# Transformer decoder layer: self-attention, cross-attention and routed experts

A Trainium2 kernel in raw Bass, and a series of changes to it. Each change is traced through the code, then its result is given.

The kernel runs one decoder layer over NT = 8 tiles of 128 tokens: masked self-attention, cross-attention and a layer of eight routed experts, each after a layer norm. PE does matmuls and transposes into the eight PSUM banks, DVE does reductions and elementwise work, ACT does exponentials, the third normalisation and most copies out of PSUM, Pool does inverse deviations, softmax scaling and the scatter, and SP issues most DMAs. Cross-attention is a software pipeline: PE and ACT walk steps 2 to 12 and DVE calls `step_work(step)`, with each stage at a fixed lag behind the step. In it `st_e2(t)` accumulates the residual stream of tile t in `x2_ps(t)`, bank 3 or 5; `ln3_sums(t)` and then `x2_copy(t)` read it, and `norm3`, `st_f2`, `choose` and `counts` turn it into expert choices. All order between engines comes from counted semaphores, including the order between two reads of one PSUM bank.

## The inputs

The reference program's inputs, by name, type and shape:

~~~text
x: float32 [2, 512, 128]
ctx_768: float32 [2, 32, 96]
L0_attn_W_attn: float32 [128, 384]
L0_attn_b_attn: float32 [384]
L0_attn_W_proj: float32 [128, 128]
L0_attn_b_proj: float32 [128]
L0_xattn_Wq: float32 [128, 1024]
L0_xattn_Wk: float32 [96, 1024]
L0_xattn_Wv: float32 [96, 1024]
L0_xattn_Wo: float32 [1024, 128]
L0_xattn_bo: float32 [128]
L0_ffn_router_w: float32 [8, 128]
L0_ffn_gate_w: float32 [8, 352, 128]
L0_ffn_up_w: float32 [8, 352, 128]
L0_ffn_down_w: float32 [8, 128, 352]
~~~

## The kernel

This version passes the check below. Parts that the changes do not touch are left out, as marked.

~~~python
from contextlib import ExitStack
import concourse.bass as bass
from concourse import mybir
F32 = mybir.dt.float32
BF16 = mybir.dt.bfloat16
I32 = mybir.dt.int32
ALU = mybir.AluOpType
ACT = mybir.ActivationFunctionType
AX = mybir.AxisListType
P = 128
B, T, D = 2, 512, 128
QT = T // P
NT = B * QT
H, DH = 16, 8
GH = 4
NG = B * H // GH
GPB = H // GH
SC = 9 * DH
MP = 2
SA = SC + MP
VW = 32
CT, CW = 32, 96
XH, XD = 16, 64
XC = XH * XD // P
XS = XH * CT
E, I = 8, 352
IC = 3
IR = I - 2 * P
PW = 2 * D + 1
RR = 32
STRIPS = P // RR
NU = (NT * P + E * (RR - 1)) // RR
NS = -(-NU // STRIPS)
READS = ((0, 1), (1, 3), (3, 6), (6, NS))
FILLS = 5
WARM_AGAIN = 3
WARM_LATER = 11
WARM = 12
YB = 4
EPS = 1e-5
LN3_LAG = 4
TA = 5
ROUND = float(1 << 23)
UNITS = 12
KU = 2 * QT
CONST_W = 3 * P + NS * STRIPS + E + NT
def max_units():
    units = []
    for qt in reversed(range(QT)):
        heads = {3: 1, 2: 1, 1: 2, 0: 2}[qt]
        units += [(qt, j, heads) for j in range(0, GH, heads)]
    return units
def decoder_layer(nc, x, ctx_t, w_attn, b_attn_qk, b_attn_v, w_proj, b_proj, wq_t, wk, wv, wo, bo,
                  router_t, gate_up, down, consts, out):
    units = max_units()
    assert len(units) == UNITS
    with ExitStack() as ctx:
        def sb(name, shape, dt=F32):
            return ctx.enter_context(nc.sbuf_tensor(name, shape, dt))
        def sem(name):
            return ctx.enter_context(nc.semaphore(name))
        q_parts_dram = nc.dram_tensor("q_parts_dram", (B, 3, DH, H, T), BF16, kind="Internal").ap()
        k_parts_dram = nc.dram_tensor("k_parts_dram", (B, 5, DH, H, T), BF16, kind="Internal").ap()
        routed_dram = nc.dram_tensor("routed_dram", (NS * P, PW), F32, kind="Internal").ap()
        cst = sb("cst", [P, CONST_W])
        ident = cst[:, 0:P]
        o0 = 3 * P
        unit_index = cst[:, o0:o0 + NS * STRIPS]
# ... lines 69 to 153 left out
        shift = sb("shift", [P, E])
        beyond = sb("beyond", [P, NT - TA, E])
        slot_e = sb("slot_e", [P, NT, E])
        slot_f = sb("slot_f", [P, NT])
# ... lines 158 to 168 left out
        ps = ctx.enter_context(nc.psum_tensor("ps", [P, 8, T], F32))
        names = """x0_in x1_in warm_ready ln1_sums w_attn_in bias_in const_in ctx_in wkv_in wqo_in proj_in xbias_in
            router_in experts_in const_ready ones_ready dve_chain pool_chain ln1_stats rstd1
            xn_ready xn_tr xn_t_ready qk_mm v_mm v_ready full_ready hi_ready rest_ready mid_ready
            low_ready parts_out0 parts_out1 stack0_first stack0_in stack1_first stack1_in ones_in
            kt_mm kt_read vt_mm vt_read kv_blk_zero a_mm a_read bm_mm bm_read unit_ready unit_read
            mparts_ready m_tr m_t_ready m_rows_even m_rows_odd st_ready exp_done masked pv_done
            o_copied o_tr attn_ready attn_tr attn_t_ready x1_mm x1_ready ln2_stats xn2_ready xn2_tr
            xn2_t_ready xs_mm ln2_sums ln3_sums xmax_ready xsum_ready xsub_ready xexp_done
            xinv_ready xp_ready xp_tr xp_t_ready x2_mm x2_ready ln3_stats xn3_ready xn3_tr
            xn3_t_ready logits_mm chosen_ready counts_mm slot_ready experts_known zero_ready
            zero_out scattered routed_in0 routed_in1 routed_in2 routed_in3 routed_tr routed_t_ready
            gate_mm up_mm silu_done hidden_ready hidden_tr hidden_t_ready y_mm y_ready out_done0
            out_done1 out_done2 out_done3 units_counted beyond_found old_slots beyond_chosen
            shift_known units_placed unit_batch_known bm_ready rstd2 rstd3 vg_ready xb_ready
            gate_up_copied down_copied last_down_copied""".split()
        s = {n: sem(n) for n in names}
        block = ctx.enter_context(nc.Block())
        def bank(n):
            return ps[:, n, :]
        def logits(lo, hi):
            return bank(7 if lo < TA else 1)[:, lo * E:hi * E]
        S_BANK = (0, 1)
        ST_BANK = (2, 4)
        O_BANK = 6
        MISC = 7
        def x2_ps(t):
            return bank(5 if t % 2 else 3)[:, 0:P]
        PREP_BANK = (0, 6)
        def tile_offsets(engine, which, n, most):
            registers = [engine.alloc_register(f"offset{which}_{n}_{j}") for j in range(STRIPS)]
            engine.load(registers, unit_expert[0:1, which, STRIPS * n:STRIPS * (n + 1)])
            return [engine.snap(reg, donate=True, min_val=0, max_val=most) for reg in registers]
        @block.sync
        def _(sp):
            sp.dma_start(x_sb[:, 0:QT, :], x[0].rearrange("(t p) d -> p t d", p=P)).then_inc(s["x0_in"], 16)
            sp.dma_start(cst[:], consts).then_inc(s["const_in"], 16)
            sp.dma_start(w_attn_sb[:], w_attn).then_inc(s["w_attn_in"], 16)
            sp.dma_start(x_sb[:, QT:NT, :], x[1].rearrange("(t p) d -> p t d", p=P)).then_inc(s["x1_in"], 16)
            sp.dma_start(ctx_sb[:], ctx_t).then_inc(s["ctx_in"], 16)
            sp.dma_start(wk_sb, wk).then_inc(s["wkv_in"], 16)
            sp.dma_start(wv_sb, wv).then_inc(s["wkv_in"], 16)
            sp.dma_start(wq_sb, wq_t.rearrange("(c p) d -> p c d", p=P)).then_inc(s["wqo_in"], 16)
            sp.dma_start(wo_sb, wo.rearrange("(c p) d -> p c d", p=P)).then_inc(s["wqo_in"], 16)
            def max_rows(i):
                sp.wait_ge(s["m_t_ready"], i + 1)
                for c in range(MP):
                    sp.dma_start(qs[SC + c:SC + c + 1, GH * i:GH * (i + 1), :],
                                 m_t[GH * c:GH * (c + 1), :]).then_inc(s["m_rows_odd" if i % 2 else "m_rows_even"], 16)
            for b in range(B):
                out_sem = s[f"parts_out{b}"]
                for p, ready in enumerate(("hi_ready", "mid_ready", "low_ready")):
                    for w, dst in ((0, q_parts_dram), (1, k_parts_dram)):
                        sp.wait_ge(s[ready], 2 * b + w + 1)
                        if w == 1 and p < 2:
                            sp.dma_start(dst[b, p:p + 4:3].rearrange("c d h t -> (d h) c t"),
                                         part[:, w, p, b, :].unsqueeze(1).to_broadcast([P, 2, T])).then_inc(out_sem, 16)
                        else:
                            sp.dma_start(dst[b, p], part[:, w, p, b, :]).then_inc(out_sem, 16)
                sp.wait_ge(out_sem, 16 * 6)
# ... lines 229 to 256 left out
        def _(act):
            def copy(dst, src):
                return nc.scalar.activation(dst, src, ACT.Copy)
            act.dma_start(b_qk_sb[:], b_attn_qk).then_inc(s["bias_in"], 16)
# ... lines 261 to 263 left out
            def transposed(b):
                act.wait_ge(s["xn_tr"], b + 1)
                copy(xn_t[:, b, :], bank(b)).then_inc(s["xn_t_ready"], 1)
            def qk_parts(b):
                act.wait_ge(s["bias_in"], 32)
# ... lines 269 to 275 left out
                for w in range(2):
                    act.wait_ge(s["rest_ready"], 2 * b + w + 1)
                    copy(part[:, w, 1, b, :], rest[:, w, b, :]).then_inc(s["mid_ready"], 1)
            def context(w, product, read, blk):
                act.wait_ge(s["kv_blk_zero"], 2)
                act.wait_ge(s[product], 1)
                for half in range(2):
                    rows = slice(64 * half, 64 * half + 64)
                    copy(blk[rows, :, :, half, :], ps[rows, 4 + w, :].rearrange("p (c b j) -> p c b j", c=XC, b=B))\
                        .then_inc(s[read], 1)
# ... lines 286 to 298 left out
            for n in range(2):
                act.wait_ge(s["a_mm"], n + 1)
                copy(a_sb[:, :, n * 256:(n + 1) * 256].rearrange("p b (c j) -> p b c j", c=4),
                     ps[:, 2 + n, :].rearrange("p (c b j) -> p b c j", c=4, b=B)).then_inc(s["a_read"], 1)
            def o_copy(i):
                act.wait_ge(s["pv_done"], QT * (i + 1))
                if i >= 1:
                    act.wait_ge(s["o_tr"], i)
                copy(o_sb[:, :], bank(O_BANK)).then_inc(s["o_copied"], 1)
            def m_copy(i):
                act.wait_ge(s["m_tr"], i + 1)
                if i >= 1:
                    act.wait_ge(s["m_rows_even" if i % 2 else "m_rows_odd"], 16 * MP * ((i - 1) // 2 + 1))
                copy(m_t[:, :], bank(MISC)[0:MP * GH, 0:T // 2].bitcast(BF16)).then_inc(s["m_t_ready"], 1)
            def exps(i, kt):
                for pair in range(2):
                    u = KU * i + 2 * kt + pair
                    act.wait_ge(s["st_ready"], u + 1)
                    if i >= 1:
                        act.wait_ge(s["pv_done"], QT * (i - 1) + kt + 1)
                    bk = ST_BANK[pair]
                    nc.scalar.activation(probs[:, kt, 2 * pair:2 * pair + 2, kt * P:T],
                                         ps[:, bk:bk + 2, kt * P:T], ACT.Exp,
                                         scale=float(DH) ** -0.5).then_inc(s["exp_done"], 1)
            m_copy(0)
            act.wait_ge(s["bm_mm"], 1)
            copy(bm_sb[:].rearrange("p b c d -> p (b c d)"),
                 ps[:, 4:6, :].rearrange("p a n -> p (a n)")).then_inc(s["bm_read"], 1)
            for i in range(NG):
                exps(i, 0)
                if i >= 1:
                    o_copy(i - 1)
                if i + 1 < NG:
                    m_copy(i + 1)
                for kt in range(1, QT):
                    exps(i, kt)
            o_copy(NG - 1)
            def x2_copy(t):
                act.wait_ge(s["ln3_sums"], t + 1)
                copy(x2[:, t, :], x2_ps(t)).then_inc(s["x2_ready"], 1)
            def norm3(t):
                act.wait_ge(s["rstd3"], t + 1)
                act.wait_ge(s["x2_ready"], t + 1)
                nc.scalar.activation(xn3[:, t, :], x2[:, t, :], ACT.Identity, scale=rstd3[:, t:t + 1],
                                     bias=shift3[:, t:t + 1]).then_inc(s["xn3_ready"], 1)
            def st_d(t):
                act.wait_ge(s["xsub_ready"], t + 1)
                nc.scalar.activation(xe[:, t % 2, :], xe[:, t % 2, :], ACT.Exp,
                                     scale=float(XD) ** -0.5).then_inc(s["xexp_done"], 1)
            def st_e(t):
                act.wait_ge(s["xp_tr"], t + 1)
                if t >= 2:
                    act.wait_ge(s["x2_mm"], t - 1)
                copy(xp_t[:, t % 2, :], bank(4)).then_inc(s["xp_t_ready"], 1)
            def st_f(t):
                act.wait_ge(s["xn3_tr"], t + 1)
                if t >= 1:
                    act.wait_ge(s["logits_mm"], t)
                copy(xn3_t[:], bank(2)[:, 0:P]).then_inc(s["xn3_t_ready"], 1)
            for step in range(2, NT + 5):
                late = step >= NT + 2
                for fn, lag in ((x2_copy, 4), (st_d, 2), (st_e, 3), (norm3, 5), (st_f, 5)) if late else \
                        ((st_d, 2), (norm3, 5), (st_e, 3), (x2_copy, 4), (st_f, 5)):
                    if 0 <= step - lag < NT:
                        fn(step - lag)
                if step == 2:
                    act.wait_ge(s["attn_tr"], 2)
                    act.wait_ge(s["x1_mm"], 1)
                    copy(attn_t[:], bank(PREP_BANK[1])).then_inc(s["attn_t_ready"], 1)
                if step == QT:
                    act.wait_ge(s["xn2_tr"], 2)
                    copy(xn2_t[:, 1, :], bank(PREP_BANK[1])).then_inc(s["xn2_t_ready"], 1)
            def mx_a(n):
                act.wait_ge(s["routed_tr"], n + 1)
                if n >= 2:
                    act.wait_ge(s["up_mm"], n - 1)
                copy(routed_t[:, n % 2, :], bank(0)[:, 0:P]).then_inc(s["routed_t_ready"], 1)
            def mx_b(n):
                act.wait_ge(s["gate_mm"], n + 1)
                if n >= 2:
                    act.wait_ge(s["hidden_ready"], n - 1)
                nc.scalar.activation(act_gate[:, n % 2, :], bank(1 + n % 2)[:, 0:I], ACT.Silu)\
                    .then_inc(s["silu_done"], 1)
            def mx_c(n):
                act.wait_ge(s["hidden_tr"], n + 1)
                if n >= 2:
                    act.wait_ge(s["y_mm"], n - 1)
                copy(hidden_t[:, n % 2, 0:2, :], bank(5)[:, 0:2 * P].rearrange("p (c q) -> p c q", c=2))
                copy(hidden_t[0:IR, n % 2, 2, :], bank(5)[0:IR, 2 * P:3 * P]).then_inc(s["hidden_t_ready"], 1)
            def copy_down(n):
                if n >= 2:
                    act.wait_ge(s["y_mm"], n - 1)
                offs = tile_offsets(act, 1, n, (E - 1) * IC * D)
                for j, off in list(enumerate(offs))[1:STRIPS - 1]:
                    copy(down_unit[:, n % 2, j - 1, :], down_sb[:, bass.ds(off, IC * D)])\
                        .then_inc(s["down_copied"], 1)
            nc.scalar.activation(warm_act[:], warm[:, 0:1], ACT.Silu)
# ... lines 396 to 399 left out
            for step in range(NS + 4):
                for fn, lag in ((mx_a, 0), (mx_b, 1), (mx_c, 2)):
                    if 0 <= step - lag < NS:
                        fn(step - lag)
                if 2 <= step - 2 < NS:
                    copy_down(step - 2)
        @block.gpsimd
        def _(pool):
# ... lines 408 to 414 left out
            def link(ins):
                chain[0] += 1
                ins.then_inc(s["pool_chain"], 1)
                pool.wait_ge(s["pool_chain"], chain[0])
            def inv_std(ln, b):
                pool.wait_ge(s[f"ln{ln + 1}_stats"], QT * (b + 1))
                tiles = slice(b * QT, (b + 1) * QT)
                link(nc.gpsimd.tensor_scalar(var_eps[:, ln, tiles], mv[:, ln, tiles, 1], EPS, None, ALU.add))
                nc.gpsimd.tensor_tensor(rstd[:, ln, tiles], var_eps[:, ln, tiles], neg_half[:, tiles], ALU.pow)\
                    .then_inc(s[f"rstd{ln + 1}"], 1)
# ... lines 425 to 437 left out
            nc.gpsimd.tensor_tensor(first_head, first_head, bo_sb[0:CT, :].unsqueeze(1).to_broadcast([CT, B, D]),
                                    ALU.add).then_inc(s["bm_ready"], 1)
            pool.wait_ge(s["v_ready"], B)
            for i in range(NG):
# ... lines 442 to 455 left out
            def inv_std3(t):
                pool.wait_ge(s["ln3_stats"], t + 1)
                link(nc.gpsimd.tensor_scalar(var3[:, t:t + 1], mv[:, 2, t, 1:2], EPS, None, ALU.add))
                nc.gpsimd.tensor_scalar(neg_mean[:, t:t + 1], mv[:, 2, t, 0:1], -1.0, None, ALU.mult)
                link(nc.gpsimd.tensor_tensor(rstd3[:, t:t + 1], var3[:, t:t + 1], neg_half[:, 0:1], ALU.pow))
                nc.gpsimd.tensor_tensor(shift3[:, t:t + 1], neg_mean[:, t:t + 1], rstd3[:, t:t + 1], ALU.mult)\
                    .then_inc(s["rstd3"], 1)
            def probabilities(t):
                pool.wait_ge(s["xinv_ready"], t + 1)
                if t >= 2:
                    pool.wait_ge(s["xp_tr"], t - 1)
                nc.gpsimd.tensor_tensor(xp[:, t % 2, :].rearrange("p (h j) -> p h j", h=XH),
                                        xe[:, t % 2, :].rearrange("p (h j) -> p h j", h=XH),
                                        xs_sum[:, t % 2, :].unsqueeze(2).to_broadcast([P, XH, CT]), ALU.mult)\
                    .then_inc(s["xp_ready"], 1)
# ... lines 471 to 478 left out
            for t in range(NT):
                pool.wait_ge(s["xn3_ready"], t + 1)
                pool.wait_ge(s["x2_ready"], t + 1)
                pool.wait_ge(s["slot_ready"], 1 if t < TA else 2)
                nc.gpsimd.indirect_dma_start(routed_dram, bass.IndirectOffsetOnAxis(ap=slot[:, t:t + 1], axis=0),
                                             row[:, t, :], None).then_inc(s["scattered"], 16)
# ... lines 485 to 494 left out
        def _(dve):
            chain = [0]
            def link(ins):
                chain[0] += 1
                ins.then_inc(s["dve_chain"], 1)
                dve.wait_ge(s["dve_chain"], chain[0])
            v = nc.vector
            for b in range(B):
                dve.wait_ge(s[f"x{b}_in"], 16)
                for t in range(b * QT, (b + 1) * QT):
                    v.bn_stats(stat[:, 0, t, :], x_sb[:, t, :]).then_inc(s["ln1_sums"], 1)
                for t in range(b * QT, (b + 1) * QT):
                    dve.wait_ge(s["ln1_sums"], t + 1)
                    v.bn_aggr(mv[:, 0, t, :], stat[:, 0, t, :]).then_inc(s["ln1_stats"], 1)
                if b == 0:
                    v.memset(ones_bf[:], 1.0)
# ... lines 511 to 521 left out
            for b in range(B):
# ... lines 523 to 536 left out
                v.tensor_tensor(v_sb[:, b * QT:(b + 1) * QT, :, :].rearrange("p t h d -> p t (h d)"),
                                ps[:, 6 + b, :].rearrange("p (t n) -> p t n", t=QT),
                                b_v_sb[:, :].unsqueeze(1).to_broadcast([P, QT, D]), ALU.add)\
                    .then_inc(s["v_ready"], 1)
            def maxima(i, lo, hi):
                if lo == 0 and i >= 2:
                    dve.wait_ge(s["mparts_ready"], i - 1)
# ... lines 544 to 550 left out
            def max_parts(i):
                dve.wait_ge(s["unit_read"], UNITS * (i + 1))
                if i >= 1:
                    dve.wait_ge(s["m_tr"], i)
                hi, low = mparts[:, :, 0, :], mparts[:, :, 1, :]
                link(v.tensor_scalar(hi, mx[:, i % 2], -1.0, None, ALU.mult))
                v.scalar_tensor_tensor(out=low, in0=mx[:, i % 2], scalar=-1.0, in1=hi, op0=ALU.mult,
                                       op1=ALU.subtract).then_inc(s["mparts_ready"], 1)
            def attn_out(i):
                dve.wait_ge(s["o_tr"], i + 1)
                o = bank(MISC).rearrange("p (t h w) -> p t h w", t=QT, h=GH)
                link(v.reciprocal(den[:], o[:, :, :, DH]))
                b, g = i // GPB, i % GPB
                v.tensor_tensor(attn[:, b * QT:(b + 1) * QT, GH * g:GH * (g + 1), :], o[:, :, :, 0:DH],
                                den[:].unsqueeze(3).to_broadcast([P, QT, GH, DH]), ALU.mult)\
                    .then_inc(s["attn_ready"], 1)
# ... lines 567 to 569 left out
            def x1_add(b):
                dve.wait_ge(s["x1_mm"], b + 1)
                dve.wait_ge(s["xb_ready"], 1)
                tiles = slice(b * QT, (b + 1) * QT)
                v.tensor_tensor(x1[:, tiles, :], bank(PREP_BANK[b] + 1).rearrange("p (t d) -> p t d", t=QT),
                                xb[:, tiles, :], ALU.add).then_inc(s["x1_ready"], 1)
            def ln2_sums(b):
                dve.wait_ge(s["x1_ready"], b + 1)
                for t in range(b * QT, (b + 1) * QT):
                    v.bn_stats(stat[:, 1, t, :], x1[:, t, :]).then_inc(s["ln2_sums"], 1)
            def ln2_stats(b):
                for t in range(b * QT, (b + 1) * QT):
                    dve.wait_ge(s["ln2_sums"], t + 1)
                    v.bn_aggr(mv[:, 1, t, :], stat[:, 1, t, :]).then_inc(s["ln2_stats"], 1)
            def norm2(b):
                dve.wait_ge(s["rstd2"], b + 1)
                dve.wait_ge(s["ln2_stats"], QT * (b + 1))
                if b >= 1:
                    dve.wait_ge(s["xn2_tr"], b)
                for t in range(b * QT, (b + 1) * QT):
                    v.tensor_scalar(xn2[:, t % QT, :], x1[:, t, :], mv[:, 1, t, 0:1], rstd[:, 1, t:t + 1],
                                    ALU.subtract, ALU.mult).then_inc(s["xn2_ready"], 1)
            for i in range(NG):
# ... lines 593 to 610 left out
            def heads(ap):
                return ap.rearrange("p (h j) -> p h j", h=XH)
            def over_keys(ap):
                return ap.unsqueeze(2).to_broadcast([P, XH, CT])
            def xmax(t):
                dve.wait_ge(s["xs_mm"], t + 1)
                v.tensor_reduce(xm[:, t % 2, :], heads(bank(t % 2)), AX.X, ALU.max).then_inc(s["xmax_ready"], 1)
            def xsub(t):
                dve.wait_ge(s["xmax_ready"], t + 1)
                if t >= 2:
                    dve.wait_ge(s["xp_ready"], t - 1)
                v.tensor_tensor(heads(xe[:, t % 2, :]), heads(bank(t % 2)), over_keys(xm[:, t % 2, :]),
                                ALU.subtract).then_inc(s["xsub_ready"], 1)
            def xsum(t):
                dve.wait_ge(s["xexp_done"], t + 1)
                v.tensor_reduce(xs_sum[:, t % 2, :], heads(xe[:, t % 2, :]), AX.X, ALU.add).then_inc(s["xsum_ready"], 1)
            def xinv(t):
                dve.wait_ge(s["xsum_ready"], t + 1)
                v.reciprocal(xs_sum[:, t % 2, :], xs_sum[:, t % 2, :]).then_inc(s["xinv_ready"], 1)
            def ln3_sums(t):
                dve.wait_ge(s["x2_mm"], t + 1)
                v.bn_stats(stat[:, 2, t, :], x2_ps(t)).then_inc(s["ln3_sums"], 1)
            def ln3_stats(t):
                dve.wait_ge(s["ln3_sums"], t + 1)
                v.bn_aggr(mv[:, 2, t, :], stat[:, 2, t, :]).then_inc(s["ln3_stats"], 1)
            xmax(0)
            xsub(0)
            attn_out(NG - 1)
            def step_work(step):
                for fn, lag in ((xsub, 2), (xmax, 1), (xsum, 2), (ln3_sums, 4), (xinv, 2), (ln3_stats, 4)):
                    if 0 <= step - lag < NT and (step, fn) != (2, xsub):
                        fn(step - lag)
                    if (step, fn) == (3, xmax):
                        x1_add(1)
                        ln2_sums(1)
                        ln2_stats(1)
                    if (step, fn) == (4, xmax):
                        norm2(1)
            def choose(batch, lo, hi):
                dve.wait_ge(s["logits_mm"], hi)
                n = hi - lo
                lg = logits(lo, hi).rearrange("p (t e) -> p t e", t=n)
                link(v.tensor_reduce(logit_max[:, lo:hi], lg, AX.X, ALU.max))
                if n <= 2:
                    for t in range(lo, hi):
                        ranked = v.scalar_tensor_tensor(out=first[:, t], in0=lg[:, t - lo], scalar=logit_max[:, t:t + 1],
                                                        in1=first_rank, op0=ALU.is_equal, op1=ALU.mult)
                    link(ranked)
                else:
                    link(v.tensor_tensor(first[:, lo:hi], lg, logit_max[:, lo:hi].unsqueeze(2).to_broadcast([P, n, E]),
                                         ALU.is_equal))
                    link(v.tensor_tensor(first[:, lo:hi], first[:, lo:hi],
                                         first_rank.unsqueeze(1).to_broadcast([P, n, E]), ALU.mult))
                link(v.tensor_reduce(first_max[:, lo:hi], first[:, lo:hi], AX.X, ALU.max))
                v.tensor_tensor(chosen_bf[:, lo:hi], first[:, lo:hi],
                                first_max[:, lo:hi].unsqueeze(2).to_broadcast([P, n, E]), ALU.is_equal)\
                    .then_inc(s["chosen_ready"], 1)
            def counted(batch, n):
                c = bank(6 + batch)
                return c[:, 0:E], c[:, E:E + n * E].rearrange("p (t e) -> p t e", t=n)
            def over_t(ap, n):
                return ap.unsqueeze(1).to_broadcast([P, n, E])
            def slots_first():
                dve.wait_ge(s["counts_mm"], 1)
                dve.wait_ge(s["chosen_ready"], 1)
                count, rank = counted(0, TA)
                link(v.tensor_scalar(units_so_far[:, 0], count, (RR - 1) / (2.0 * RR), ROUND, ALU.add, ALU.add))
                link(v.tensor_scalar(units_new[:, 0], units_so_far[:, 0], ROUND, None, ALU.subtract))
                link(v.tensor_tensor_scan(units_end[:, 1:1 + E], units_new[:, 0], zeros_e[:], 0.0, ALU.add, ALU.add))
                start = units_end[:, 0:E]
                link(v.scalar_tensor_tensor(out=slot_e[:, 0:TA], in0=over_t(start, TA), scalar=float(RR), in1=rank,
                                            op0=ALU.mult, op1=ALU.add))
                link(v.tensor_tensor(slot_e[:, 0:TA], slot_e[:, 0:TA], chosen_bf[:, 0:TA], ALU.mult))
                link(v.tensor_reduce(slot_f[:, 0:TA], slot_e[:, 0:TA], AX.X, ALU.add))
                v.tensor_copy(slot[:, 0:TA], slot_f[:, 0:TA]).then_inc(s["slot_ready"], 1)
                link(v.tensor_tensor(old_end[:], start, units_new[:, 0], ALU.add))
            def slots_second():
# ... lines 688 to 699 left out
                v.tensor_tensor_scan(units_end[:, 1 + E:1 + 2 * E], units_new[:, 1], zeros_e[:], units_end[:, E:E + 1],
                                     ALU.add, ALU.add).then_inc(s["units_placed"], 1)
                v.scalar_tensor_tensor(out=slot_e[:, tiles], in0=over_t(old_start, n), scalar=float(RR), in1=rank,
                                       op0=ALU.mult, op1=ALU.add).then_inc(s["old_slots"], 1)
                dve.wait_ge(s["beyond_found"], 1)
                v.tensor_tensor(beyond[:], beyond[:], chosen_bf[:, tiles], ALU.mult).then_inc(s["beyond_chosen"], 1)
# ... lines 706 to 737 left out
            def mx_b(n):
                dve.wait_ge(s["silu_done"], n + 1)
                dve.wait_ge(s["up_mm"], n + 1)
                if n >= 2:
                    dve.wait_ge(s["hidden_tr"], n - 1)
                v.tensor_tensor(hidden[:, n % 2, :], bank(3 + n % 2)[:, 0:I], act_gate[:, n % 2, :], ALU.mult)\
                    .then_inc(s["hidden_ready"], 1)
            def mx_d(n):
                dve.wait_ge(s["y_mm"], n + 1)
                for c, (n0, _) in enumerate(READS):
                    if n == n0:
                        dve.wait_ge(s[f"routed_in{c}"], 16)
                if n >= YB:
                    dve.wait_ge(s[f"out_done{n % YB}"], 16 * (n // YB))
                v.tensor_tensor(y_sb[:, n % YB, :], bank(6 + n % 2)[:, 0:D], routed[:, n, D:2 * D], ALU.add)\
                    .then_inc(s["y_ready"], 1)
            def copy_last_down(n):
                if n >= 2:
                    dve.wait_ge(s["y_mm"], n - 1)
                j = STRIPS - 1
                off = dve.value_load(unit_expert[0:1, 1, STRIPS * n + j:STRIPS * n + j + 1],
                                     min_val=0, max_val=(E - 1) * IC * D)
                v.tensor_copy(down_unit[:, n % 2, j - 1, :], down_sb[:, bass.ds(off, IC * D)])\
                    .then_inc(s["last_down_copied"], 1)
            def copy_gate_up(n):
                if n >= 2:
                    dve.wait_ge(s["up_mm"], n - 1)
                offs = tile_offsets(dve, 0, n, (E - 1) * 2 * I)
                for j, off in list(enumerate(offs))[1:]:
                    v.tensor_copy(gate_up_unit[:, n % 2, j - 1, :], gate_up_sb[:, bass.ds(off, 2 * I)])\
                        .then_inc(s["gate_up_copied"], 1)
# ... lines 769 to 783 left out
        def _(pe):
            def mm(o, lhs, rhs, start=True, stop=True):
                return nc.tensor.matmul(o, lhs, rhs, start=start, stop=stop)
            pe.wait_ge(s["warm_ready"], 1)
# ... lines 788 to 790 left out
            def transpose_input(b):
                for t in range(QT):
                    n = b * QT + t
                    pe.wait_ge(s["xn_ready"], n + 1)
                    last = nc.tensor.transpose(bank(b)[:, t * P:(t + 1) * P], xn[:, n, :], ident)
                last.then_inc(s["xn_tr"], 1)
            def qkv(b):
                pe.wait_ge(s["w_attn_in"], 16)
                pe.wait_ge(s["xn_t_ready"], b + 1)
                for w in range(2):
                    if b >= 1:
                        pe.wait_ge(s["hi_ready"], w + 1)
                    mm(bank(2 + w), w_attn_sb[:, w * D:(w + 1) * D], xn_t[:, b, :]).then_inc(s["qk_mm"], 1)
                for t in range(QT):
                    last = mm(bank(6 + b)[:, t * D:(t + 1) * D], xn_t[:, b, t * P:(t + 1) * P],
                              w_attn_sb[:, 2 * D:3 * D])
                last.then_inc(s["v_mm"], 1)
            def context(w, name, wt):
                for c in range(XC):
                    last = mm(bank(4 + w)[:, c * B * CT:(c + 1) * B * CT], wt[:, c * P:(c + 1) * P], ctx_sb[:])
                last.then_inc(s[name], 1)
# ... lines 812 to 821 left out
            def fold_a(c):
                if c == 0:
                    pe.wait_ge(s["wqo_in"], 32)
                    pe.wait_ge(s["kt_read"], 2)
                    pe.wait_ge(s["hi_ready"], 2 * B)
                last = mm(bank(2 + c // 4)[:, (c % 4) * P:(c % 4 + 1) * P], wq_sb[:, c, :],
                          k_blk[:, c].rearrange("p b h j -> p (b h j)"))
                if c % 4 == 3:
                    last.then_inc(s["a_mm"], 1)
            def fold_b(c):
# ... lines 832 to 837 left out
                if c == XC - 1:
                    last.then_inc(s["bm_mm"], 1)
            def scores(i, lo, hi):
                for u in range(lo, hi):
                    qt, j0, heads = units[u]
# ... lines 843 to 852 left out
            def max_transposes(i):
                pe.wait_ge(s["mparts_ready"], i + 1)
                if i >= 3:
                    pe.wait_ge(s["attn_ready"], i - 2)
                for qt in range(QT):
                    last = nc.tensor.transpose(bank(MISC)[0:MP * GH, qt * P // 2:(qt + 1) * P // 2].bitcast(BF16),
                                               mparts[:, qt].rearrange("p c h -> p (c h)"), ident_bf)
                last.then_inc(s["m_tr"], 1)
            def scores_t(i, kt, pair):
                if kt == 0 and pair == 0:
                    pe.wait_ge(s["m_rows_odd" if i % 2 else "m_rows_even"], 16 * MP * (i // 2 + 1))
                u = KU * i + 2 * kt + pair
                if u >= 2:
# ... lines 866 to 882 left out
            def o_transposes(i):
                pe.wait_ge(s["o_copied"], i + 1)
                pe.wait_ge(s["m_t_ready"], min(i + 3, NG))
                if i >= 1:
                    pe.wait_ge(s["attn_ready"], i)
                for qt in range(QT):
                    last = nc.tensor.transpose(bank(MISC)[:, qt * P:(qt + 1) * P], o_sb[:, qt * P:(qt + 1) * P], ident)
                last.then_inc(s["o_tr"], 1)
# ... lines 891 to 905 left out
            def attn_transposes(b):
                pe.wait_ge(s["attn_ready"], GPB * (b + 1))
                if b == 0:
                    pe.wait_ge(s["unit_read"], UNITS * NG)
                for t in range(QT):
                    last = nc.tensor.transpose(bank(PREP_BANK[b])[:, t * P:(t + 1) * P],
                                               attn[:, b * QT + t].rearrange("p h d -> p (h d)"), ident)
                last.then_inc(s["attn_tr"], 1)
            def project(b):
                pe.wait_ge(s["proj_in"], 16)
                pe.wait_ge(s["attn_t_ready"], b + 1)
                for t in range(QT):
                    last = mm(bank(PREP_BANK[b] + 1)[:, t * P:(t + 1) * P], attn_t[:, t * P:(t + 1) * P], w_proj_sb[:])
                last.then_inc(s["x1_mm"], 1)
            def xn2_transposes(b):
                for t in range(QT):
                    pe.wait_ge(s["xn2_ready"], b * QT + t + 1)
                    last = nc.tensor.transpose(bank(PREP_BANK[b])[:, t * P:(t + 1) * P], xn2[:, t, :], ident)
                last.then_inc(s["xn2_tr"], 1)
            def cross_scores(t):
                pe.wait_ge(s["xn2_t_ready"], t // QT + 1)
                if t >= 2:
                    pe.wait_ge(s["xsub_ready"], t - 1)
                mm(bank(t % 2), xn2_t[:, t // QT, (t % QT) * P:(t % QT + 1) * P], a_sb[:, t // QT, :])\
                    .then_inc(s["xs_mm"], 1)
            for i in range(NG):
# ... lines 932 to 954 left out
                        project(0)
                    if (i, kt) == (NG - 1, 0):
                        xn2_transposes(0)
                    if (i, kt) == (NG - 1, 2):
                        cross_scores(0)
            cross_scores(1)
            weighted(NG - 1, QT - 1)
            o_transposes(NG - 1)
            attn_transposes(1)
            pe.wait_ge(s["exp_done"], KU * NG)
            def st_e(t):
                pe.wait_ge(s["xp_ready"], t + 1)
                if t >= 1:
                    pe.wait_ge(s["xp_t_ready"], t)
                for c in range(4):
                    last = nc.tensor.transpose(bank(4)[:, c * P:(c + 1) * P], xp[:, t % 2, c * P:(c + 1) * P], ident)
                last.then_inc(s["xp_tr"], 1)
            def st_e2(t):
                pe.wait_ge(s["x1_ready"], t // QT + 1)
                if t >= 2:
                    pe.wait_ge(s["x2_ready"], t - 1)
                mm(x2_ps(t), ident, x1[:, t, :], start=True, stop=False)
                pe.wait_ge(s["xp_t_ready"], t + 1)
                if t == 0:
                    pe.wait_ge(s["bm_ready"], 1)
                for c in range(4):
                    last = mm(x2_ps(t), xp_t[:, t % 2, c * P:(c + 1) * P], bm_sb[:, t // QT, c, :],
                              start=False, stop=(c == 3))
                last.then_inc(s["x2_mm"], 1)
            def st_f(t):
                pe.wait_ge(s["xn3_ready"], t + 1)
                if t >= 1:
                    pe.wait_ge(s["xn3_t_ready"], t)
                nc.tensor.transpose(bank(2)[:, 0:P], xn3[:, t, :], ident).then_inc(s["xn3_tr"], 1)
            def st_f2(t):
                pe.wait_ge(s["xn3_t_ready"], t + 1)
                if t == 0:
                    pe.wait_ge(s["router_in"], 16)
                    pe.wait_ge(s["x1_ready"], B)
                if t == TA:
                    pe.wait_ge(s["xsub_ready"], NT)
                mm(logits(t, t + 1), xn3_t[:], router_sb[:]).then_inc(s["logits_mm"], 1)
            def counts(batch, lo, hi):
                o = bank(6 + batch)
                if batch == 0:
                    pe.wait_ge(s["xn2_t_ready"], B)
                    pe.wait_ge(s["x1_ready"], B)
                started = []
                def add(place, lhs, t, stop=False):
                    started.append(1)
                    return mm(o[:, place * E:(place + 1) * E], lhs, chosen_bf[:, t, :], start=len(started) == 1, stop=stop)
                for t in range(lo):
                    add(0, unit_share[:], t)
                    for k in range(hi - lo):
                        add(1 + k, ones_bf[:], t)
                pe.wait_ge(s["chosen_ready"], batch + 1)
                for t in range(lo, hi):
                    add(0, unit_share[:], t)
                for t in range(lo, hi):
                    for before in range(lo, t):
                        add(1 + t - lo, ones_bf[:], before)
                    last = add(1 + t - lo, before_bf, t, stop=t == hi - 1)
                last.then_inc(s["counts_mm"], 1)
            for step in range(2, NT + 5):
                late = step >= NT + 2
                for fn, lag in ((st_e, 3), (st_e2, 3), (st_f, 5), (st_f2, 5)) if late else \
                        ((st_e, 3), (cross_scores, 0), (st_f, 5), (st_e2, 3), (st_f2, 5)):
                    if 0 <= step - lag < NT and (step, fn) != (QT, cross_scores):
                        fn(step - lag)
                    if (step, fn) == (TA + 5, st_e2):
                        counts(0, 0, TA)
                    if (step, fn) == (2, cross_scores):
                        project(1)
                    if (step, fn) == (QT, st_e):
                        xn2_transposes(1)
                    if (step, fn) == (QT, st_e2):
                        cross_scores(QT)
            counts(1, TA, NT)
            pe.wait_ge(s["experts_in"], 32)
            pe.wait_ge(s["experts_known"], 2)
            first_gate_up = {}
            def find_gate_up(n):
                first_gate_up[n] = pe.value_load(unit_expert[0:1, 0, STRIPS * n:STRIPS * n + 1],
                                                 min_val=0, max_val=(E - 1) * 2 * I)
            find_gate_up(0)
            for _ in range(WARM_LATER):
                mm(bank(0), warm[:, 0:P], warm[:])
            def mx_a(n):
                for c, (n0, _) in enumerate(READS):
                    if n == n0:
                        pe.wait_ge(s[f"routed_in{c}"], 16)
                if n >= 1:
                    pe.wait_ge(s["routed_t_ready"], n)
                nc.tensor.transpose(bank(0)[:, 0:P], routed[:, n, 0:D], ident).then_inc(s["routed_tr"], 1)
            def mx_b(n):
                off = first_gate_up[n]
                pe.wait_ge(s["routed_t_ready"], n + 1)
                pe.wait_ge(s["gate_up_copied"], (STRIPS - 1) * (n + 1))
                for start, base, name, free in ((0, 1, "gate_mm", "silu_done"), (I, 3, "up_mm", "hidden_ready")):
                    if n >= 2:
                        pe.wait_ge(s[free], n - 1)
                    mm(bank(base + n % 2)[0:RR, 0:I], routed_t[:, n % 2, 0:RR], gate_up_sb[:, bass.ds(off + start, I)])
                    for j in range(1, STRIPS):
                        strip = slice(RR * j, RR * (j + 1))
                        last = mm(bank(base + n % 2)[strip, 0:I], routed_t[:, n % 2, strip],
                                  gate_up_unit[:, n % 2, j - 1, start:start + I])
                    last.then_inc(s[name], 1)
            def mx_c(n):
                pe.wait_ge(s["hidden_ready"], n + 1)
                if n >= 1:
                    pe.wait_ge(s["hidden_t_ready"], n)
                nc.tensor.transpose(bank(5)[:, 0:P], hidden[:, n % 2, 0:P], ident)
                nc.tensor.transpose(bank(5)[:, P:2 * P], hidden[:, n % 2, P:2 * P], ident)
                nc.tensor.transpose(bank(5)[0:IR, 2 * P:3 * P], hidden[:, n % 2, 2 * P:I], ident)\
                    .then_inc(s["hidden_tr"], 1)
# ... lines 1070 to 1092 left out
def kernel(**inputs):
# ... lines 1094 to 1134 left out
    for name, v in arrays.items():
        v = _np.ascontiguousarray(v)
        feed[f"in_{name}"] = v
        args[name] = nc.dram_tensor(f"in_{name}", v.shape, _mybir.dt.from_np(v.dtype), kind="ExternalInput").ap()
    out = nc.dram_tensor("out_0", (B, T, D), F32, kind="ExternalOutput").ap()
# ... lines 1140 to 1143 left out
~~~

## The check

Each version is built for the chip and then run in the instruction-level simulator with its race detector on. The run must end, and the outputs must be finite and agree with the reference within bounds. A version can fail by a data race (a PSUM bank conflict among them), a semaphore race, a deadlock, NaN or inf, wrong values, a read of memory that it has not written, or a refusal by the build. The simulator fills memory that was never written with NaN and refuses most reads of bytes that still belong to an earlier tile.

## Change 1, to the kernel above

~~~diff
--- before.py
+++ after.py
@@ -34,7 +34,7 @@
 READS = ((0, 1), (1, 3), (3, 6), (6, NS))
 FILLS = 5
 WARM_AGAIN = 3
-WARM_LATER = 11
+WARM_LATER = 20
 WARM = 12
 YB = 4
 EPS = 1e-5
@@ -334,7 +334,7 @@
                     exps(i, kt)
             o_copy(NG - 1)
             def x2_copy(t):
-                act.wait_ge(s["ln3_sums"], t + 1)
+                act.wait_ge(s["x2_mm"], t + 1)
                 copy(x2[:, t, :], x2_ps(t)).then_inc(s["x2_ready"], 1)
             def norm3(t):
                 act.wait_ge(s["rstd3"], t + 1)
~~~

The change raises WARM_LATER from 11 to 20 and makes x2_copy(t) wait for x2_mm, where it waited for ln3_sums. Two things are to be checked: whether st_e2(t) writes x2_ps(t) only after bn_stats in ln3_sums(t - 2) has read it, and whether x2_copy(t) and ln3_sums(t) are allowed to read the same bank with no order between them.

`st_e2(t)` writes `x2_ps(t)` in PE step t + 3. Its wait for `x2_ready` at t - 1 now reaches `x2_copy(t - 2)` only. For t = 2 to 6, `st_f(t - 2)` stands ahead of it and waits for `xn3_ready` at t - 1, which lies behind `rstd3`, `ln3_stats` and `ln3_sums` at t - 1. For t = 7, `st_e(7)` waits for `xp_ready` at 8, hence for `xinv(7)`, queued on the strict-FIFO DVE behind `ln3_sums(5)`. The first place holds.

`x2_copy(0)` on ACT and `ln3_sums(0)` on DVE both wait for `x2_mm` at 1, and both read bank 3 on all 128 partitions. Through `st_d(2)`, ACT has waited for DVE up to `xsub(2)`; through `xsum(2)`, DVE has waited for ACT up to `st_d(2)`. Neither wait covers the other read. The Trainium skill, "PSUM — Partial Sum Buffer", counts two reads of one bank and quadrant as a collision with wrong data, so these reads race.

Verdict: it fails with a data race.

Result: the version failed with a data race.

~~~text
PsumBankConflict: PSUM bank conflict (core 0): Activation READ(ps) and the earlier DVE READ(ps) both use PSUM bank 3, partitions 0-31, and nothing orders them: the earlier instruction is DVE instruction #209 and engine Activation is only synchronized with DVE instructions through #202. Two engines may not access one 2048-byte PSUM bank within the same 32-partition quadrant at the same time, reads included and whether or not their bytes overlap (here partitions 0-127 on DVE and 0-127 on Activation): the bank is one single-ported RAM per partition and the hardware does not arbitrate. On trn2 the NEFF runs to completion and NRT reports TRAINIUM_NC_ERROR_TYPE_PSUM_COLLISION (NRT_EXEC_COMPLETED_WITH_ERR, code 1004), a colliding read can return corrupted data and a colliding Activation or DVE write is mostly dropped; measured for every pairing of a PE write, an Activation read or write and a DVE read or write in one block, clean across quadrants and across banks. Order the two with a semaphore wait, or put them on different banks. (neuron-cc's scheduler fences such pairs, in a pass concourse does not run; Tile serializes the accesses to each PSUM bank.)
[cut]
~~~

## Change 2, to the kernel above

~~~diff
--- before.py
+++ after.py
@@ -34,7 +34,7 @@
 READS = ((0, 1), (1, 3), (3, 6), (6, NS))
 FILLS = 5
 WARM_AGAIN = 3
-WARM_LATER = 11
+WARM_LATER = 20
 WARM = 12
 YB = 4
 EPS = 1e-5
@@ -187,13 +187,11 @@
         def bank(n):
             return ps[:, n, :]
         def logits(lo, hi):
-            return bank(7 if lo < TA else 1)[:, lo * E:hi * E]
+            return bank(5 if lo < TA else 1)[:, lo * E:hi * E]
         S_BANK = (0, 1)
         ST_BANK = (2, 4)
         O_BANK = 6
         MISC = 7
-        def x2_ps(t):
-            return bank(5 if t % 2 else 3)[:, 0:P]
         PREP_BANK = (0, 6)
         def tile_offsets(engine, which, n, most):
             registers = [engine.alloc_register(f"offset{which}_{n}_{j}") for j in range(STRIPS)]
@@ -333,12 +331,8 @@
                 for kt in range(1, QT):
                     exps(i, kt)
             o_copy(NG - 1)
-            def x2_copy(t):
-                act.wait_ge(s["ln3_sums"], t + 1)
-                copy(x2[:, t, :], x2_ps(t)).then_inc(s["x2_ready"], 1)
             def norm3(t):
                 act.wait_ge(s["rstd3"], t + 1)
-                act.wait_ge(s["x2_ready"], t + 1)
                 nc.scalar.activation(xn3[:, t, :], x2[:, t, :], ACT.Identity, scale=rstd3[:, t:t + 1],
                                      bias=shift3[:, t:t + 1]).then_inc(s["xn3_ready"], 1)
             def st_d(t):
@@ -357,8 +351,8 @@
                 copy(xn3_t[:], bank(2)[:, 0:P]).then_inc(s["xn3_t_ready"], 1)
             for step in range(2, NT + 5):
                 late = step >= NT + 2
-                for fn, lag in ((x2_copy, 4), (st_d, 2), (st_e, 3), (norm3, 5), (st_f, 5)) if late else \
-                        ((st_d, 2), (norm3, 5), (st_e, 3), (x2_copy, 4), (st_f, 5)):
+                for fn, lag in ((st_d, 2), (st_e, 3), (norm3, 5), (st_f, 5)) if late else \
+                        ((st_d, 2), (norm3, 5), (st_e, 3), (st_f, 5)):
                     if 0 <= step - lag < NT:
                         fn(step - lag)
                 if step == 2:
@@ -627,9 +621,12 @@
             def xinv(t):
                 dve.wait_ge(s["xsum_ready"], t + 1)
                 v.reciprocal(xs_sum[:, t % 2, :], xs_sum[:, t % 2, :]).then_inc(s["xinv_ready"], 1)
+            def x2_add(t):
+                dve.wait_ge(s["x2_mm"], t + 1)
+                v.tensor_tensor(x2[:, t, :], bank(3)[:, 0:P], x1[:, t, :], ALU.add).then_inc(s["x2_ready"], 1)
             def ln3_sums(t):
-                dve.wait_ge(s["x2_mm"], t + 1)
-                v.bn_stats(stat[:, 2, t, :], x2_ps(t)).then_inc(s["ln3_sums"], 1)
+                dve.wait_ge(s["x2_ready"], t + 1)
+                v.bn_stats(stat[:, 2, t, :], x2[:, t, :]).then_inc(s["ln3_sums"], 1)
             def ln3_stats(t):
                 dve.wait_ge(s["ln3_sums"], t + 1)
                 v.bn_aggr(mv[:, 2, t, :], stat[:, 2, t, :]).then_inc(s["ln3_stats"], 1)
@@ -637,7 +634,7 @@
             xsub(0)
             attn_out(NG - 1)
             def step_work(step):
-                for fn, lag in ((xsub, 2), (xmax, 1), (xsum, 2), (ln3_sums, 4), (xinv, 2), (ln3_stats, 4)):
+                for fn, lag in ((xsub, 2), (xmax, 1), (xsum, 2), (x2_add, 4), (xinv, 2), (ln3_sums, 4), (ln3_stats, 4)):
                     if 0 <= step - lag < NT and (step, fn) != (2, xsub):
                         fn(step - lag)
                     if (step, fn) == (3, xmax):
@@ -970,16 +967,14 @@
                     last = nc.tensor.transpose(bank(4)[:, c * P:(c + 1) * P], xp[:, t % 2, c * P:(c + 1) * P], ident)
                 last.then_inc(s["xp_tr"], 1)
             def st_e2(t):
-                pe.wait_ge(s["x1_ready"], t // QT + 1)
-                if t >= 2:
-                    pe.wait_ge(s["x2_ready"], t - 1)
-                mm(x2_ps(t), ident, x1[:, t, :], start=True, stop=False)
                 pe.wait_ge(s["xp_t_ready"], t + 1)
                 if t == 0:
                     pe.wait_ge(s["bm_ready"], 1)
+                if t >= 1:
+                    pe.wait_ge(s["x2_ready"], t)
                 for c in range(4):
-                    last = mm(x2_ps(t), xp_t[:, t % 2, c * P:(c + 1) * P], bm_sb[:, t // QT, c, :],
-                              start=False, stop=(c == 3))
+                    last = mm(bank(3)[:, 0:D], xp_t[:, t % 2, c * P:(c + 1) * P], bm_sb[:, t // QT, c, :],
+                              start=(c == 0), stop=(c == 3))
                 last.then_inc(s["x2_mm"], 1)
             def st_f(t):
                 pe.wait_ge(s["xn3_ready"], t + 1)
@@ -990,7 +985,6 @@
                 pe.wait_ge(s["xn3_t_ready"], t + 1)
                 if t == 0:
                     pe.wait_ge(s["router_in"], 16)
-                    pe.wait_ge(s["x1_ready"], B)
                 if t == TA:
                     pe.wait_ge(s["xsub_ready"], NT)
                 mm(logits(t, t + 1), xn3_t[:], router_sb[:]).then_inc(s["logits_mm"], 1)
@@ -1021,7 +1015,7 @@
                         ((st_e, 3), (cross_scores, 0), (st_f, 5), (st_e2, 3), (st_f2, 5)):
                     if 0 <= step - lag < NT and (step, fn) != (QT, cross_scores):
                         fn(step - lag)
-                    if (step, fn) == (TA + 5, st_e2):
+                    if (step, fn) == (TA + 5, st_f2):
                         counts(0, 0, TA)
                     if (step, fn) == (2, cross_scores):
                         project(1)
~~~

The change moves the residual add from the PE to a DVE x2_add, drops x2_copy, keeps the product in bank 3, puts early logits in bank 5 and issues counts later. Two things are to be checked: whether rstd3 alone guarantees that x2 is written before norm3 reads it, and whether the waits on x2_ready, chosen_ready and counts_mm form no cycle between PE and DVE.

`x2_add(t)` writes `x2[:, t, :]` in `step_work(t + 4)` and raises `x2_ready`. `ln3_sums(t)` waits for `x2_ready` at t + 1, `ln3_stats(t)` for `ln3_sums` at t + 1, and `inv_std3(t)` for `ln3_stats` at t + 1 before it raises `rstd3`. `norm3(t)` waits for `rstd3` at t + 1, so the write is complete.

`st_e2(t)`, PE step t + 3, waits for `x2_ready` at t, from `x2_add(t - 1)`; that needs `x2_mm` at t, from PE's previous step. The same wait frees bank 3. `choose` needs `logits_mm` at 5, from `st_f2(4)` behind `st_e2(6)` and so `step_work(9)`; the kernel above asks for that too, since ACT issues `st_f(4)` behind `x2_copy(5)`. `counts(0, 0, TA)` stands behind `st_e2(7)` and `st_f2(5)`, hence `x2_add(6)` in `step_work(10)`; the kernel above needs `step_work(10)` there through `x2_copy(6)` ahead of ACT's `st_e(7)`. The waits on `chosen_ready` and `counts_mm` ask DVE for no later step, and no circle forms.

Verdict: it passes the check.

Result: the version passed the check.

## Change 3, to the kernel above

~~~diff
--- before.py
+++ after.py
@@ -34,7 +34,7 @@
 READS = ((0, 1), (1, 3), (3, 6), (6, NS))
 FILLS = 5
 WARM_AGAIN = 3
-WARM_LATER = 11
+WARM_LATER = 20
 WARM = 12
 YB = 4
 EPS = 1e-5
@@ -187,7 +187,7 @@
         def bank(n):
             return ps[:, n, :]
         def logits(lo, hi):
-            return bank(7 if lo < TA else 1)[:, lo * E:hi * E]
+            return bank(5 if lo < TA else 1)[:, lo * E:hi * E]
         S_BANK = (0, 1)
         ST_BANK = (2, 4)
         O_BANK = 6
~~~

The change raises WARM_LATER to 20 and moves the logits of the first TA tiles from bank 7 to bank 5. Two things are to be checked: whether those logits stay intact in bank 5 until choose reads them, given st_e2 for odd t, and whether x2_ps(t) for odd t stays intact until ln3_sums and x2_copy read it, given st_f2.

`logits(t, t + 1)` for t = 0 to 4 is columns 8t to 8t + 7 of bank 5, and `x2_ps(t)` for odd t is columns 0 to 127 of the same bank. `st_f2(0)` writes columns 0 to 7 in PE step 5; `st_e2(3)` overwrites them in step 6, and `st_e2(5)` overwrites columns 0 to 23 in step 8. `choose` waits for `logits_mm` at 5, raised in step 9. So the early logits are lost; that fault gives wrong values, which appear only once `choose` reads.

In step 6 PE issues `st_e2(3)`, which raises `x2_mm` to 4, and directly after it `st_f2(1)`. The latter waits for `xn3_t_ready` at 2 and writes columns 8 to 15. ACT raises that count in its step 6, ahead of `x2_copy(3)` in step 7, so it covers no read of `x2_ps(3)`. `ln3_sums(3)` waits for `x2_mm` at 4 only, which does not cover `st_f2(1)`. The PE write and the `bn_stats` read of bank 5 are unordered and race, before `choose` can show the lost logits.

Verdict: it fails with a data race.

Result: the version failed with a data race.

~~~text
PsumBankConflict: PSUM bank conflict (core 0): DVE READ(ps) and the earlier PE WRITE(ps) both use PSUM bank 5, partitions 0-31, and nothing orders them: the earlier instruction is PE instruction #722 and engine DVE is only synchronized with PE instructions through #721. Two engines may not access one 2048-byte PSUM bank within the same 32-partition quadrant at the same time, reads included and whether or not their bytes overlap (here partitions 0-127 on PE and 0-127 on DVE): the bank is one single-ported RAM per partition and the hardware does not arbitrate. On trn2 the NEFF runs to completion and NRT reports TRAINIUM_NC_ERROR_TYPE_PSUM_COLLISION (NRT_EXEC_COMPLETED_WITH_ERR, code 1004), a colliding read can return corrupted data and a colliding Activation or DVE write is mostly dropped; measured for every pairing of a PE write, an Activation read or write and a DVE read or write in one block, clean across quadrants and across banks. Order the two with a semaphore wait, or put them on different banks. (neuron-cc's scheduler fences such pairs, in a pass concourse does not run; Tile serializes the accesses to each PSUM bank.)
[cut]
~~~

## Change 4, to the kernel above

~~~diff
--- before.py
+++ after.py
@@ -34,7 +34,7 @@
 READS = ((0, 1), (1, 3), (3, 6), (6, NS))
 FILLS = 5
 WARM_AGAIN = 3
-WARM_LATER = 11
+WARM_LATER = 20
 WARM = 12
 YB = 4
 EPS = 1e-5
@@ -357,8 +357,8 @@
                 copy(xn3_t[:], bank(2)[:, 0:P]).then_inc(s["xn3_t_ready"], 1)
             for step in range(2, NT + 5):
                 late = step >= NT + 2
-                for fn, lag in ((x2_copy, 4), (st_d, 2), (st_e, 3), (norm3, 5), (st_f, 5)) if late else \
-                        ((st_d, 2), (norm3, 5), (st_e, 3), (x2_copy, 4), (st_f, 5)):
+                for fn, lag in ((st_d, 2), (st_e, 3), (x2_copy, 4), (norm3, 5), (st_f, 5)) if late else \
+                        ((st_d, 2), (x2_copy, 4), (norm3, 5), (st_e, 3), (st_f, 5)):
                     if 0 <= step - lag < NT:
                         fn(step - lag)
                 if step == 2:
@@ -990,7 +990,6 @@
                 pe.wait_ge(s["xn3_t_ready"], t + 1)
                 if t == 0:
                     pe.wait_ge(s["router_in"], 16)
-                    pe.wait_ge(s["x1_ready"], B)
                 if t == TA:
                     pe.wait_ge(s["xsub_ready"], NT)
                 mm(logits(t, t + 1), xn3_t[:], router_sb[:]).then_inc(s["logits_mm"], 1)
@@ -1021,7 +1020,7 @@
                         ((st_e, 3), (cross_scores, 0), (st_f, 5), (st_e2, 3), (st_f2, 5)):
                     if 0 <= step - lag < NT and (step, fn) != (QT, cross_scores):
                         fn(step - lag)
-                    if (step, fn) == (TA + 5, st_e2):
+                    if (step, fn) == (TA + 5, st_f2):
                         counts(0, 0, TA)
                     if (step, fn) == (2, cross_scores):
                         project(1)
~~~

The change raises WARM_LATER to 20, issues x2_copy before norm3, removes the x1_ready wait from st_f2 and issues counts(0, 0, TA) after st_f2. Two things are to be checked: whether x1_add(1) has read bank 7 before st_f2(0) writes logits there, and whether the new orders of x2_copy and counts leave no circular wait among PE, ACT and DVE.

`project(1)` writes bank 7; `x1_add(1)` reads it in `step_work(3)` and raises `x1_ready` to 2. `ln2_sums(1)`, next on DVE, waits for that 2, and `norm2(1)` follows in `step_work(4)` and raises `xn2_ready` to 8. PE waits for 8 in `xn2_transposes(1)`, step 4, while `st_f2(0)` is in step 5. Bank 7 is read before the first logits reach it.

In step k ACT's `x2_copy(k - 4)` needs `ln3_sums(k - 4)` from `step_work(k)`. That needs `st_e2(k - 4)` of PE step k - 1 and, through `xsum(k - 2)`, the `st_d(k - 2)` ahead of the copy; neither needs `norm3(k - 5)`, which `st_f(k - 5)` first uses in PE step k. `counts(0, 0, TA)` needs `logits_mm` at 5 through `chosen_ready`, raised in step 9. Ahead of it `st_f2(5)` needs `norm3(5)`, behind `x2_copy(6)` and `step_work(10)`. The kernel above needs `step_work(10)` there too, since `st_e2(7)` needs ACT's `st_e(7)`, issued behind `x2_copy(6)`. `counts_mm` demands no later DVE step, and no circle forms.

Verdict: it passes the check.

Result: the version passed the check.

## Change 5, on top of change 4

~~~diff
--- before.py
+++ after.py
@@ -187,13 +187,13 @@
         def bank(n):
             return ps[:, n, :]
         def logits(lo, hi):
-            return bank(7 if lo < TA else 1)[:, lo * E:hi * E]
+            return bank(5 if lo < TA else 1)[:, lo * E:hi * E]
         S_BANK = (0, 1)
         ST_BANK = (2, 4)
         O_BANK = 6
         MISC = 7
         def x2_ps(t):
-            return bank(5 if t % 2 else 3)[:, 0:P]
+            return bank(3)[:, (t % 2) * P:(t % 2 + 1) * P]
         PREP_BANK = (0, 6)
         def tile_offsets(engine, which, n, most):
             registers = [engine.alloc_register(f"offset{which}_{n}_{j}") for j in range(STRIPS)]
@@ -334,7 +334,7 @@
                     exps(i, kt)
             o_copy(NG - 1)
             def x2_copy(t):
-                act.wait_ge(s["ln3_sums"], t + 1)
+                act.wait_ge(s["x2_mm"], t + 1)
                 copy(x2[:, t, :], x2_ps(t)).then_inc(s["x2_ready"], 1)
             def norm3(t):
                 act.wait_ge(s["rstd3"], t + 1)
~~~

The change moves early logits to bank 5, places both parities of x2_ps in bank 3 and makes x2_copy wait for x2_mm. Two things are to be checked: whether st_e2(t) writes bank 3 only when no read of x2_ps(t - 1) can be in progress, and whether ln3_sums(t - 2) has read its columns before st_e2(t) overwrites them.

`st_e2(1)` opens with an identity matmul into bank 3 behind `x1_ready` at 1; the `x2_ready` wait begins at t = 2. So reads of `x2_ps(0)` are not ordered against it, and the first place is open. At the second place, for t = 2 to 6, `st_f(t - 2)` stands ahead of `st_e2(t)` and needs `xn3_ready` at t - 1, hence `ln3_sums` at t - 1. For t = 7, `st_e(7)` needs `xinv(7)`, queued behind `ln3_sums(5)` on the strict-FIFO DVE. The columns have been read.

What decides is a third place. `x2_copy(0)` on ACT and `ln3_sums(0)` on DVE both wait for `x2_mm` at 1 and both read bank 3. DVE has waited for ACT up to `st_d(2)`, through `xexp_done` at 3 in `xsum(2)`; ACT issues `x2_copy(0)` right after it. ACT has waited for DVE up to `xsub(2)`. Both reads are released by `st_e2(0)` in PE step 3, and neither wait covers the other read, so this pair races whatever `st_e2(1)` does.

Verdict: it fails with a data race.

Result: the version failed with a data race.

~~~text
PsumBankConflict: PSUM bank conflict (core 0): DVE READ(ps) and the earlier Activation READ(ps) both use PSUM bank 3, partitions 0-31, and nothing orders them: the earlier instruction is Activation instruction #115 and engine DVE is only synchronized with Activation instructions through #114. Two engines may not access one 2048-byte PSUM bank within the same 32-partition quadrant at the same time, reads included and whether or not their bytes overlap (here partitions 0-127 on Activation and 0-127 on DVE): the bank is one single-ported RAM per partition and the hardware does not arbitrate. On trn2 the NEFF runs to completion and NRT reports TRAINIUM_NC_ERROR_TYPE_PSUM_COLLISION (NRT_EXEC_COMPLETED_WITH_ERR, code 1004), a colliding read can return corrupted data and a colliding Activation or DVE write is mostly dropped; measured for every pairing of a PE write, an Activation read or write and a DVE read or write in one block, clean across quadrants and across banks. Order the two with a semaphore wait, or put them on different banks. (neuron-cc's scheduler fences such pairs, in a pass concourse does not run; Tile serializes the accesses to each PSUM bank.)
[cut]
~~~
